# A change to a kernel

A Trainium2 kernel in Tile for eight cores. Each change is traced through the code before it is run; then its result is given, and at the end why.

## The inputs

From the reference program:

~~~python
kernel_name = 'mk_adj_ffn_d1_adj_r2_af4866'
~~~

The reference program's inputs, by name, type and shape, before any split over the cores:

~~~text
x: bfloat16 [4096, 128]
adj: bfloat16 [4096, 4096]
L0_gnn_h0: bfloat16 [4096, 128]
L0_gnn_a: bfloat16 [256, 1]
L0_gnn_temp: bfloat16 [5]
L0_ffn_gamma: bfloat16 [128]
L0_ffn_beta: bfloat16 [128]
L0_ffn_Wr: bfloat16 [128, 8]
L0_ffn_br: bfloat16 [8]
L0_ffn_W1: bfloat16 [8, 128, 256]
L0_ffn_b1: bfloat16 [8, 256]
L0_ffn_W2: bfloat16 [8, 256, 128]
L0_ffn_b2: bfloat16 [8, 128]
~~~

## The kernel

This version passes the check below.

~~~python
from concourse import mybir
F32 = mybir.dt.float32
BF = mybir.dt.bfloat16
ACTF = mybir.ActivationFunctionType
ALU = mybir.AluOpType
GROUPS = [list(range(8))]
EPS = 1e-5
THRESH = 1e-6
NPRE = 3
def input_shard_spec():
    rows = ("core_a", "core_b", "hbm")
    return {
        "x": (rows, None),
        "adj": (rows, None),
        "L0_gnn_h0": (rows, None),
    }
class Pinned:
    def __init__(self, tc, eng):
        self._tc, self._eng = tc, eng
    def __getattr__(self, name):
        fn = getattr(self._eng, name)
        def call(*a, **k):
            ins = fn(*a, **k)
            self._tc.keep_in_program_order(ins)
            return ins
        return call
def gather(tc, every, mine, after_send=None):
    with tc.collective(replica_groups=GROUPS, shared_outs=[every], sems=1) as cc:
        inc = cc.remote_dma_broadcast_einops(every, mine, remote_sem=cc.sems[0], repeat="R p c -> S p R c")
        if after_send is not None:
            after_send()
        cc.wait_inc(cc.sems[0], inc, acquire=[every])
def kernel(tc, ins, outs):
    nc = tc.nc
    G = nc.gpsimd
    V, S, T, SP = (Pinned(tc, e) for e in (nc.vector, nc.scalar, nc.tensor, nc.sync))
    x_d, adj_d, h0_d = ins["x"], ins["adj"], ins["L0_gnn_h0"]
    out_d = outs[0]
    with tc.sbuf_pool(name="c", bufs=1) as cp, tc.sbuf_pool(name="w", bufs=2) as wp, \
            tc.psum_pool(name="ps", bufs=1) as pp:
        x = cp.tile([128, 4, 128], BF, name="x")
        SP.dma_start(out=x[:], in_=x_d[:, :].rearrange("(p t) f -> p t f", t=4))
        adj = cp.tile([128, 8, 4, 512], BF, name="adj")
        adj_v = adj_d[:, :].rearrange("(p t) (r c) -> p t r c", t=4, r=8)
        for r in range(NPRE):
            SP.dma_start(out=adj[:, r], in_=adj_v[:, :, r, :])
        a2 = cp.tile([128, 2], BF, name="a2")
        S.dma_start(out=a2[:], in_=ins["L0_gnn_a"][:, :].rearrange("(k f) o -> f (k o)", k=2))
        temp = cp.tile([128, 5], BF, name="temp")
        S.dma_start(out=temp[:], in_=ins["L0_gnn_temp"][:].partition_broadcast(128))
        S.preload_act_table_set("natural_log_exp_and_others")
        idf = cp.tile([128, 128], F32, name="idf")
        idb = cp.tile([128, 128], BF, name="idb")
        ones = cp.tile([128, 128], BF, name="ones")
        b2 = cp.tile([128, 128], BF, name="b2")
        wwp = cp.tile([128, 4, 128], BF, name="wwp")
        V.memset(idb[:], 0.0)
        G.affine_select(out=idb[:], in_=idb[:], compare_op=ALU.not_equal, fill=1.0, base=0,
                        pattern=[[-1, 128]], channel_multiplier=1)
        epst = cp.tile([128, 4], F32, name="epst")
        V.memset(epst[:, 0:1], EPS)
        V.memset(epst[:, 2:4], -0.5)
        V.memset(ones[:], 1.0)
        V.memset(idf[:], 0.0)
        G.affine_select(out=idf[:], in_=idf[:], compare_op=ALU.not_equal, fill=1.0, base=0,
                        pattern=[[-1, 128]], channel_multiplier=1)
        V.memset(b2[:], 0.0)
        V.memset(wwp[:], 0.0)
        minef = cp.tile([128, 266], F32, name="minef")
        mine = minef[:].bitcast(BF)
        mine_x = mine[:, 0:516].rearrange("p (t c) -> p t c", t=4)
        everyf = cp.tile([128, 8, 266], F32, name="everyf")
        every = everyf[:].bitcast(BF)
        ev1 = every[:, :, 0:516].rearrange("p r (t c) -> p r t c", t=4)
        evq = every[:, :, 516:524].rearrange("p r (t c) -> p r t c", t=4)
        evC = everyf[:, :, 262:266]
        pT = cp.tile([128, 32, 512], BF, name="pT")
        pts = {}
        def flip(g):
            r, h = g // 2, g % 2
            pt = pp.tile([128, 2, 512], BF, name="pt", bufs=3)
            av = adj[:, r].rearrange("p t (q m) -> p t q m", m=4)
            for k in range(2):
                for t in range(4):
                    T.transpose(pt[:, k, t * 128:(t + 1) * 128], av[:, t, :, 2 * h + k], idb[:])
            pts[g] = pt
        def warm(n):
            scratch = pp.tile([128, 512], F32, name="ms")
            for _ in range(n):
                T.matmul(scratch[:], lhsT=idb[:], rhs=wwp[:].rearrange("p t c -> p (t c)"), start=True, stop=True)
        def stash(g):
            S.activation(pT[:, 2 * g:2 * g + 2], pts[g][:], ACTF.Copy)
            pts[g] = None
        iot = cp.tile([128, 2, 8], F32, name="iot")
        for e in range(8):
            V.memset(iot[:, :, e], float(e))
        xT = cp.tile([128, 512], BF, name="xT")
        psx = pp.tile([128, 4, 128], BF, name="ms")
        for t in range(4):
            T.transpose(psx[:, t], x[:, t], idb[:])
        S.activation(xT[:], psx[:].rearrange("p t c -> p (t c)"), ACTF.Copy)
        st = cp.tile([128, 4, 6], F32, name="st")
        mv = cp.tile([128, 4, 2], F32, name="mv")
        for t in range(4):
            V.bn_stats(out=st[:, t], in_=x[:, t])
        for t in range(4):
            V.bn_aggr(out=mv[:, t], in_=st[:, t])
        rstd = cp.tile([128, 4], F32, name="rstd")
        S.activation(rstd[:], mv[:, :, 1], ACTF.Ln, bias=epst[:, 0:1])
        S.activation(rstd[:], rstd[:], ACTF.Exp, scale=-0.5)
        psf = pp.tile([128, 5, 2], F32, name="ms")
        T.matmul(psf[:, 4], lhsT=ones[:], rhs=a2[:], start=True, stop=True)
        for t in range(4):
            T.matmul(psf[:, t], lhsT=xT[:, t * 128:(t + 1) * 128], rhs=a2[:], start=True, stop=True)
        flip(0)
        sa = cp.tile([128, 2], F32, name="sa")
        fn = cp.tile([128, 2, 4], F32, name="fn")
        V.tensor_copy(sa[:], psf[:, 4])
        for k in (1, 0):
            V.scalar_tensor_tensor(fn[:, k], mv[:, :, 0], sa[:, k:k + 1], psf[:, 0:4, k], ALU.mult, ALU.subtract)
        V.tensor_tensor(fn[:], fn[:], rstd[:].unsqueeze(1).to_broadcast([128, 2, 4]), ALU.mult)
        B2b = mine_x[:, :, 128]
        S.activation(B2b, fn[:, 1], ACTF.Exp, scale=-0.2)
        S.activation(minef[:, 262:266], fn[:, 1], ACTF.Exp, scale=-0.8)
        flip(1)
        sc = cp.tile([128, 4], F32, name="sc")
        B2 = cp.tile([128, 4], F32, name="B2")
        bq = cp.tile([128, 4], F32, name="bq")
        mine_q = mine[:, 516:524].rearrange("p (t c) -> p t c", t=4)
        V.tensor_tensor(sc[:], rstd[:], B2b, ALU.mult)
        for t in range(4):
            V.tensor_scalar(mine_x[:, t, 0:128], x[:, t], mv[:, t, 0:1], sc[:, t:t + 1], ALU.subtract, ALU.mult)
            if t == 0:
                V.tensor_tensor(bq[:], B2b, B2b, ALU.mult)
                V.tensor_copy(B2[:], B2b)
            if t == 1:
                V.tensor_copy(mine_q[:, :, 0], bq[:])
            if t == 2:
                V.tensor_tensor(mine_q[:, :, 1], bq[:], mine_q[:, :, 0], ALU.subtract)
        def release():
            tc.keep_in_program_order(G.memset(adj[:, NPRE, 0, 0:2], 0.0))
        gather(tc, everyf[:], minef[:], release)
        for r in range(NPRE, 8):
            SP.dma_start(out=adj[:, r], in_=adj_v[:, :, r, :])
        h0 = cp.tile([128, 4, 128], BF, name="h0")
        SP.dma_start(out=h0[:], in_=h0_d[:, :].rearrange("(p t) f -> p t f", t=4))
        w1 = cp.tile([128, 8, 256], BF, name="w1")
        SP.dma_start(out=w1[:], in_=ins["L0_ffn_W1"][:, :, :].rearrange("e d h -> d e h"))
        w2 = cp.tile([128, 8, 2, 128], BF, name="w2")
        SP.dma_start(out=w2[:], in_=ins["L0_ffn_W2"][:, :, :].rearrange("e (p k) d -> p e k d", k=2))
        b1 = cp.tile([128, 8, 2], BF, name="b1")
        SP.dma_start(out=b1[:], in_=ins["L0_ffn_b1"][:, :].rearrange("e (p k) -> p e k", k=2))
        SP.dma_start(out=b2[0:8], in_=ins["L0_ffn_b2"][:, :])
        gb = cp.tile([128, 2], BF, name="gb")
        SP.dma_start(out=gb[:, 0:1], in_=ins["L0_ffn_gamma"][:].unsqueeze(1))
        SP.dma_start(out=gb[:, 1:2], in_=ins["L0_ffn_beta"][:].unsqueeze(1))
        wr = cp.tile([128, 8], BF, name="wr")
        SP.dma_start(out=wr[:], in_=ins["L0_ffn_Wr"][:, :])
        br = cp.tile([128, 8], BF, name="br")
        SP.dma_start(out=br[:], in_=ins["L0_ffn_br"][:].partition_broadcast(128))
        stash(0)
        flip(2)
        stash(1)
        psr = pp.tile([128, 512], F32, name="ms")
        for t in range(4):
            T.matmul(psr[:, t * 128:(t + 1) * 128], lhsT=fn[:, 0, t:t + 1].to_broadcast([128, 128]), rhs=idf[:],
                     start=True, stop=True)
        R = cp.tile([128, 512], BF, name="R")
        S.activation(R[:], psr[:], ACTF.Exp, scale=-0.8)
        S.preload_act_table_set("gelu_and_others")
        stash(2)
        for g in range(3, 2 * NPRE):
            flip(g)
            stash(g)
        coe = cp.tile([128, 5], F32, name="coe")
        om = cp.tile([128, 5], F32, name="om")
        S.activation(coe[:], temp[:], ACTF.Tanh, scale=0.5)
        V.tensor_scalar(om[:], coe[:], -0.5, 0.5, ALU.mult, ALU.add)
        V.tensor_scalar(coe[:], coe[:], 0.5, 0.5, ALU.mult, ALU.add)
        c01 = cp.tile([128, 2], F32, name="c01")
        V.tensor_tensor(c01[:, 0:1], om[:, 1:2], coe[:, 0:1], ALU.mult)
        V.tensor_tensor(c01[:, 1:2], om[:, 1:2], om[:, 0:1], ALU.mult)
        xl = cp.tile([128, 4, 128], F32, name="xl")
        for t in range(4):
            V.tensor_scalar(xl[:, t], x[:, t], mv[:, t, 0:1], rstd[:, t:t + 1], ALU.subtract, ALU.mult)
        acc = [pp.tile([128, 2, 512], F32, name=f"acc{h}") for h in range(2)]
        sqs = {}
        def weigh(g):
            r, h = g // 2, g % 2
            tmp = wp.tile([128, 2, 512], BF, name="tmp", bufs=3)
            for k in range(2):
                V.tensor_scalar(tmp[:, k], R[:], evC[:, r, 2 * h + k:2 * h + k + 1], 1.0, ALU.mult, ALU.max)
            dst = pT[:, 2 * g:2 * g + 2]
            V.tensor_tensor(dst, tmp[:], dst if pts[g] is None else pts[g][:], ALU.mult)
            sq = wp.tile([128, 2, 512], BF, name="sq", bufs=3)
            S.activation(sq[:], dst, ACTF.Square)
            sqs[g] = sq
        def prop(g, t):
            for k in range(2):
                j = 2 * g + k
                T.matmul(acc[t // 2][:, t % 2, 0:129], lhsT=pT[:, j, t * 128:(t + 1) * 128], rhs=ev1[:, j // 4, j % 4],
                         start=(j == 0), stop=(j == 31), skip_group_check=True)
        def squares(g, t):
            for k in range(2):
                j = 2 * g + k
                T.matmul(acc[t // 2][:, t % 2, 129:131], lhsT=sqs[g][:, k, t * 128:(t + 1) * 128],
                         rhs=evq[:, j // 4, j % 4], start=False, stop=(j == 31), skip_group_check=True)
        for g in range(16):
            if 2 * NPRE <= g + 2 < 16:
                flip(g + 2)
            weigh(g)
            if g >= 1:
                for t in range(4):
                    prop(g - 1, t)
            if g >= 2:
                for t in range(4):
                    squares(g - 2, t)
        for t in range(4):
            prop(15, t)
        for t in range(4):
            squares(14, t)
            squares(15, t)
        rl = cp.tile([128, 4], F32, name="rl")
        rs = cp.tile([128, 4], F32, name="rs")
        ncc = cp.tile([128, 4], F32, name="ncc")
        u = cp.tile([128, 4, 128], F32, name="u")
        vt = cp.tile([128, 4, 128], F32, name="vt")
        feat = cp.tile([128, 4, 128], F32, name="feat")
        featb = [cp.tile([128, 256], BF, name=f"featb{h}") for h in range(2)]
        every2 = [cp.tile([128, 8, 256], BF, name=f"every2{h}") for h in range(2)]
        s2 = cp.tile([128, 4], F32, name="s2")
        hv = [slice(0, 2), slice(2, 4)]
        for h in range(2):
            V.reciprocal(rl[:, hv[h]], acc[h][:, :, 128])
        for t in range(4):
            S.activation(u[:, t], acc[t // 2][:, t % 2, 0:128], ACTF.Copy, scale=rl[:, t:t + 1])
        for h in range(2):
            V.tensor_reduce(s2[:, hv[h]], acc[h][:, :, 129:131], mybir.AxisListType.X, ALU.add)
        for h in range(2):
            V.scalar_tensor_tensor(rs[:, hv[h]], s2[:, hv[h]], 0.5, rl[:, hv[h]], ALU.mult, ALU.mult)
        V.tensor_tensor(rs[:], rs[:], rl[:], ALU.mult)
        V.tensor_scalar(ncc[:], rs[:], om[:, 2:3], None, ALU.subtract)
        for h in range(2):
            s = hv[h]
            for t in (2 * h, 2 * h + 1):
                V.scalar_tensor_tensor(vt[:, t], xl[:, t], ncc[:, t:t + 1], u[:, t], ALU.mult, ALU.subtract)
            V.tensor_scalar(feat[:, s], vt[:, s], THRESH, -THRESH, ALU.min, ALU.max)
            V.tensor_tensor(feat[:, s], feat[:, s], vt[:, s], ALU.subtract)
            for t in (2 * h, 2 * h + 1):
                S.activation(featb[h][:, (t % 2) * 128:(t % 2) * 128 + 128], feat[:, t], ACTF.Copy,
                             scale=B2[:, t:t + 1])
            gather(tc, every2[h][:], featb[h][:])
        warm(16)
        kk = cp.tile([128, 4], F32, name="kk")
        base = cp.tile([128, 4, 128], F32, name="base")
        alpha = cp.tile([128, 4], F32, name="alpha")
        x2 = cp.tile([128, 4, 128], F32, name="x2")
        V.tensor_scalar(kk[:], rs[:], coe[:, 1:2], c01[:, 0:1], ALU.mult, ALU.add)
        V.tensor_scalar(alpha[:], kk[:], coe[:, 3:4], None, ALU.mult)
        V.tensor_scalar(alpha[:], alpha[:], -1.0, coe[:, 1:2], ALU.mult, ALU.add)
        V.tensor_tensor(alpha[:], alpha[:], rl[:], ALU.mult)
        V.scalar_tensor_tensor(base[:], h0[:], c01[:, 1:2], x[:], ALU.mult, ALU.add)
        for t in range(4):
            V.scalar_tensor_tensor(base[:, t], feat[:, t], kk[:, t:t + 1], base[:, t], ALU.mult, ALU.add)
        gbf = cp.tile([128, 2], F32, name="gbf")
        V.tensor_scalar(gbf[:, 0:1], gb[:, 0:1], (1.0 + EPS) ** -0.5, None, ALU.mult)
        V.tensor_copy(gbf[:, 1:2], gb[:, 1:2])
        wrf = cp.tile([128, 8], F32, name="wrf")
        V.tensor_copy(wrf[:], wr[:])
        acc2 = [pp.tile([128, 2, 512], F32, name=f"acc{h}") for h in range(2)]
        def prop2(t, hj):
            for r in range(8):
                for m in (0, 1):
                    j = 4 * r + 2 * hj + m
                    T.matmul(acc2[t // 2][:, t % 2, 0:128], lhsT=pT[:, j, t * 128:(t + 1) * 128],
                             rhs=every2[hj][:, r, m * 128:(m + 1) * 128],
                             start=(hj == 0 and r == 0 and m == 0), stop=(hj == 1 and r == 7 and m == 1))
        xc = cp.tile([128, 4, 128], F32, name="xc")
        xnf = cp.tile([128, 512], F32, name="xnf")
        xnb = cp.tile([128, 512], BF, name="xnb")
        ww = cp.tile([128, 4, 8], F32, name="ww")
        y = cp.tile([128, 4, 128], F32, name="y")
        outb = [cp.tile([128, 256], BF, name=f"outb{h}") for h in range(2)]
        allo = [cp.tile([128, 8, 256], BF, name=f"allo{h}") for h in range(2)]
        st2 = cp.tile([128, 4, 6], F32, name="st2")
        mv2 = cp.tile([128, 4, 2], F32, name="mv2")
        rstd2 = cp.tile([128, 4], F32, name="rstd2")
        lg = cp.tile([128, 4, 8], F32, name="lg")
        m8 = cp.tile([128, 4, 8], F32, name="m8")
        dd = cp.tile([128, 4], F32, name="dd")
        mi = cp.tile([128, 4, 8], mybir.dt.uint32, name="mi")
        mif = cp.tile([128, 4, 2], F32, name="mif")
        e1 = cp.tile([128, 4, 8], F32, name="e1")
        e2 = cp.tile([128, 4, 8], F32, name="e2")
        wwT = cp.tile([128, 512], BF, name="wwT")
        def norm(h):
            s = slice(2 * h, 2 * h + 2)
            for t in (2 * h, 2 * h + 1):
                V.scalar_tensor_tensor(x2[:, t], acc2[h][:, t % 2, 0:128], alpha[:, t:t + 1], base[:, t],
                                       ALU.mult, ALU.subtract if False else ALU.add)
                V.bn_stats(out=st2[:, t], in_=x2[:, t])
                V.bn_aggr(out=mv2[:, t], in_=st2[:, t])
            V.tensor_scalar(rstd2[:, s], mv2[:, s, 1], EPS * EPS / (1.0 + EPS), None, ALU.add)
            G.tensor_tensor(rstd2[:, s], rstd2[:, s], epst[:, 2:4], ALU.pow)
            for t in (2 * h, 2 * h + 1):
                V.tensor_scalar(xc[:, t], x2[:, t], mv2[:, t, 0:1], rstd2[:, t:t + 1], ALU.subtract, ALU.mult)
        def turn(h):
            pxt = pp.tile([128, 256], F32, name="ms")
            for t in (2 * h, 2 * h + 1):
                T.transpose(pxt[:, (t % 2) * 128:(t % 2) * 128 + 128], xc[:, t], idf[:])
            c = slice(256 * h, 256 * h + 256)
            S.activation(xnb[:, c], pxt[:], ACTF.Identity, scale=gbf[:, 0:1], bias=gbf[:, 1:2])
            V.tensor_scalar(xnf[:, c], pxt[:], gbf[:, 0:1], gbf[:, 1:2], ALU.mult, ALU.add)
        def route_mm(h):
            plg = pp.tile([128, 2, 8], F32, name="ms")
            for t in (2 * h, 2 * h + 1):
                T.matmul(plg[:, t % 2], lhsT=xnf[:, t * 128:(t + 1) * 128], rhs=wrf[:], start=True, stop=True)
            return plg
        def route(h, plg):
            s = slice(2 * h, 2 * h + 2)
            V.tensor_tensor(lg[:, s], plg[:], br[:].unsqueeze(1).to_broadcast([128, 2, 8]), ALU.add)
            for t in (2 * h, 2 * h + 1):
                V.max(out=m8[:, t], in_=lg[:, t])
            for t in (2 * h, 2 * h + 1):
                V.max_index(out=mi[:, t], in_max=m8[:, t], in_values=lg[:, t])
            V.tensor_tensor(dd[:, s], m8[:, s, 0], m8[:, s, 1], ALU.subtract)
            S.activation(dd[:, s], dd[:, s], ACTF.Tanh, scale=0.5)
            V.tensor_copy(mif[:, s], mi[:, s, 0:2])
            V.tensor_tensor(e1[:, s], iot[:], mif[:, s, 0:1].to_broadcast([128, 2, 8]), ALU.is_equal)
            V.tensor_tensor(e2[:, s], iot[:], mif[:, s, 1:2].to_broadcast([128, 2, 8]), ALU.is_equal)
            V.tensor_tensor(ww[:, s], e1[:, s], e2[:, s], ALU.add)
            V.tensor_tensor(e1[:, s], e1[:, s], e2[:, s], ALU.subtract)
            V.scalar_tensor_tensor(e1[:, s], e1[:, s], 0.5, dd[:, s].unsqueeze(2).to_broadcast([128, 2, 8]),
                                   ALU.mult, ALU.mult)
            V.scalar_tensor_tensor(ww[:, s], ww[:, s], 0.5, e1[:, s], ALU.mult, ALU.add)
            V.tensor_copy(wwp[:, s, 0:8], ww[:, s])
        def bias2(h):
            c = slice(256 * h, 256 * h + 256)
            pw = pp.tile([128, 256], BF, name="ms")
            for t in (2 * h, 2 * h + 1):
                T.transpose(pw[:, (t % 2) * 128:(t % 2) * 128 + 128], wwp[:, t], idb[:])
            V.tensor_copy(wwT[:, c], pw[:])
            pb = pp.tile([128, 2, 128], F32, name="ms")
            for t in (2 * h, 2 * h + 1):
                T.matmul(pb[:, t % 2], lhsT=wwT[:, t * 128:(t + 1) * 128], rhs=b2[:], start=True, stop=True)
            V.tensor_tensor(x2[:, 2 * h:2 * h + 2], x2[:, 2 * h:2 * h + 2], pb[:], ALU.add)
        hs, yps = {}, {}
        def mm1(h, e):
            hs[h, e] = []
            for k in range(2):
                p = pp.tile([128, 512], F32, name="pt", bufs=3)
                wv = w1[:, e].rearrange("d (q m) -> d q m", m=2)[:, :, k]
                T.matmul(p[:, 0:256], lhsT=wv, rhs=xnb[:, 256 * h:256 * h + 256], start=True, stop=True)
                hh = wp.tile([128, 256], BF, name=f"h{k}", bufs=4)
                S.activation(hh[:], p[:, 0:256], ACTF.Gelu, bias=b1[:, e, k:k + 1])
                hs[h, e].append(hh)
        def mm2(h, e):
            if e % 4 == 0:
                yps[h, e // 4] = pp.tile([128, 4, 2, 128], F32, name=f"acc{e // 4}")
            yp = yps[h, e // 4][:, e % 4]
            for t in range(2):
                for k in range(2):
                    T.matmul(yp[:, t], lhsT=hs[h, e][k][:, t * 128:t * 128 + 128], rhs=w2[:, e, k],
                             start=(k == 0), stop=(k == 1))
        def add(h, e):
            yp = yps[h, e // 4][:, e % 4]
            for t in (2 * h, 2 * h + 1):
                prev = x2[:, t] if e == 0 else y[:, t]
                dst = outb[h][:, (t % 2) * 128:(t % 2) * 128 + 128] if e == 7 else y[:, t]
                V.scalar_tensor_tensor(dst, yp[:, t % 2], ww[:, t, e:e + 1], prev, ALU.mult, ALU.add)
        out_v = out_d[:, :].rearrange("(r p t) f -> p r (t f)", r=8, t=4)
        def finish(h):
            gather(tc, allo[h][:], outb[h][:])
            SP.dma_start(out=out_v[:, :, 256 * h:256 * h + 256], in_=allo[h][:])
        for t in (0, 1):
            prop2(t, 0)
        for t in (0, 1):
            prop2(t, 1)
        norm(0)
        prop2(2, 0)
        prop2(3, 0)
        prop2(2, 1)
        turn(0)
        prop2(3, 1)
        norm(1)
        mm1(0, 0)
        plg0 = route_mm(0)
        mm1(0, 1)
        mm1(0, 2)
        route(0, plg0)
        mm2(0, 0)
        bias2(0)
        turn(1)
        add(0, 0)
        mm1(0, 3)
        mm2(0, 1)
        add(0, 1)
        plg1 = route_mm(1)
        route(1, plg1)
        mm1(0, 4)
        mm2(0, 2)
        add(0, 2)
        bias2(1)
        todo = [(0, e) for e in range(3, 8)] + [(1, e) for e in range(8)]
        for i, u_ in enumerate(todo):
            if i + 2 < len(todo):
                mm1(*todo[i + 2])
            mm2(*u_)
            add(*u_)
            if u_[1] == 7:
                finish(u_[0])
~~~

## The check

Each version is built for the chip and then run in the instruction-level simulator with its race detector on. The run must end, and the outputs must be finite and agree with the reference within bounds. A version can fail by a data race, a semaphore race, a deadlock, NaN or inf, wrong values, a read of memory that it has not written, or a refusal by the build. The simulator fills memory that was never written with NaN and refuses most reads of bytes that still belong to an earlier tile. Tile gives a tile its slot at its first write; tiles of one tag take their slots in the order in which the code first writes them, while other ready work may be reordered; a deadlock over slots is found when the kernel is built.

## Change 1, to the kernel above

~~~diff
--- before.py
+++ after.py
@@ -30,6 +30,12 @@
         if after_send is not None:
             after_send()
         cc.wait_inc(cc.sems[0], inc, acquire=[every])
+def gather2(tc, every, mine):
+    with tc.collective(replica_groups=GROUPS, shared_outs=every, sems=2) as cc:
+        incs = [cc.remote_dma_broadcast_einops(e, m, remote_sem=sem, repeat="R p c -> S p R c")
+                for e, m, sem in zip(every, mine, cc.sems)]
+        for e, inc, sem in zip(every, incs, cc.sems):
+            cc.wait_inc(sem, inc, acquire=[e])
 def kernel(tc, ins, outs):
     nc = tc.nc
     G = nc.gpsimd
@@ -88,8 +94,11 @@
             scratch = pp.tile([128, 512], F32, name="ms")
             for _ in range(n):
                 T.matmul(scratch[:], lhsT=idb[:], rhs=wwp[:].rearrange("p t c -> p (t c)"), start=True, stop=True)
-        def stash(g):
-            S.activation(pT[:, 2 * g:2 * g + 2], pts[g][:], ACTF.Copy)
+        def stash(g, vec=False):
+            if vec:
+                V.tensor_copy(pT[:, 2 * g:2 * g + 2], pts[g][:])
+            else:
+                S.activation(pT[:, 2 * g:2 * g + 2], pts[g][:], ACTF.Copy)
             pts[g] = None
         iot = cp.tile([128, 2, 8], F32, name="iot")
         for e in range(8):
@@ -167,22 +176,24 @@
                      start=True, stop=True)
         R = cp.tile([128, 512], BF, name="R")
         S.activation(R[:], psr[:], ACTF.Exp, scale=-0.8)
+        flip(3)
+        stash(2, True)
+        flip(4)
+        xl = cp.tile([128, 4, 128], F32, name="xl")
+        for t in range(4):
+            V.tensor_scalar(xl[:, t], x[:, t], mv[:, t, 0:1], rstd[:, t:t + 1], ALU.subtract, ALU.mult)
+        stash(3, True)
+        flip(5)
         S.preload_act_table_set("gelu_and_others")
-        stash(2)
-        for g in range(3, 2 * NPRE):
-            flip(g)
-            stash(g)
         coe = cp.tile([128, 5], F32, name="coe")
         om = cp.tile([128, 5], F32, name="om")
+        c01 = cp.tile([128, 2], F32, name="c01")
         S.activation(coe[:], temp[:], ACTF.Tanh, scale=0.5)
-        V.tensor_scalar(om[:], coe[:], -0.5, 0.5, ALU.mult, ALU.add)
-        V.tensor_scalar(coe[:], coe[:], 0.5, 0.5, ALU.mult, ALU.add)
-        c01 = cp.tile([128, 2], F32, name="c01")
-        V.tensor_tensor(c01[:, 0:1], om[:, 1:2], coe[:, 0:1], ALU.mult)
-        V.tensor_tensor(c01[:, 1:2], om[:, 1:2], om[:, 0:1], ALU.mult)
-        xl = cp.tile([128, 4, 128], F32, name="xl")
-        for t in range(4):
-            V.tensor_scalar(xl[:, t], x[:, t], mv[:, t, 0:1], rstd[:, t:t + 1], ALU.subtract, ALU.mult)
+        def coefficients():
+            V.tensor_scalar(om[:], coe[:], -0.5, 0.5, ALU.mult, ALU.add)
+            V.tensor_scalar(coe[:], coe[:], 0.5, 0.5, ALU.mult, ALU.add)
+            V.tensor_tensor(c01[:, 0:1], om[:, 1:2], coe[:, 0:1], ALU.mult)
+            V.tensor_tensor(c01[:, 1:2], om[:, 1:2], om[:, 0:1], ALU.mult)
         acc = [pp.tile([128, 2, 512], F32, name=f"acc{h}") for h in range(2)]
         sqs = {}
         def weigh(g):
@@ -209,6 +220,8 @@
             if 2 * NPRE <= g + 2 < 16:
                 flip(g + 2)
             weigh(g)
+            if g == 4:
+                coefficients()
             if g >= 1:
                 for t in range(4):
                     prop(g - 1, t)
@@ -249,7 +262,7 @@
             for t in (2 * h, 2 * h + 1):
                 S.activation(featb[h][:, (t % 2) * 128:(t % 2) * 128 + 128], feat[:, t], ACTF.Copy,
                              scale=B2[:, t:t + 1])
-            gather(tc, every2[h][:], featb[h][:])
+        gather2(tc, [e[:] for e in every2], [f[:] for f in featb])
         warm(16)
         kk = cp.tile([128, 4], F32, name="kk")
         base = cp.tile([128, 4, 128], F32, name="base")
@@ -297,8 +310,10 @@
             s = slice(2 * h, 2 * h + 2)
             for t in (2 * h, 2 * h + 1):
                 V.scalar_tensor_tensor(x2[:, t], acc2[h][:, t % 2, 0:128], alpha[:, t:t + 1], base[:, t],
-                                       ALU.mult, ALU.subtract if False else ALU.add)
+                                       ALU.mult, ALU.add)
+            for t in (2 * h, 2 * h + 1):
                 V.bn_stats(out=st2[:, t], in_=x2[:, t])
+            for t in (2 * h, 2 * h + 1):
                 V.bn_aggr(out=mv2[:, t], in_=st2[:, t])
             V.tensor_scalar(rstd2[:, s], mv2[:, s, 1], EPS * EPS / (1.0 + EPS), None, ALU.add)
             G.tensor_tensor(rstd2[:, s], rstd2[:, s], epst[:, 2:4], ALU.pow)
@@ -343,7 +358,7 @@
             pb = pp.tile([128, 2, 128], F32, name="ms")
             for t in (2 * h, 2 * h + 1):
                 T.matmul(pb[:, t % 2], lhsT=wwT[:, t * 128:(t + 1) * 128], rhs=b2[:], start=True, stop=True)
-            V.tensor_tensor(x2[:, 2 * h:2 * h + 2], x2[:, 2 * h:2 * h + 2], pb[:], ALU.add)
+            V.tensor_tensor(y[:, 2 * h:2 * h + 2], y[:, 2 * h:2 * h + 2], pb[:], ALU.add)
         hs, yps = {}, {}
         def mm1(h, e):
             hs[h, e] = []
@@ -383,29 +398,37 @@
         turn(0)
         prop2(3, 1)
         norm(1)
-        mm1(0, 0)
+        for e in range(3):
+            mm1(0, e)
         plg0 = route_mm(0)
-        mm1(0, 1)
-        mm1(0, 2)
-        route(0, plg0)
         mm2(0, 0)
-        bias2(0)
-        turn(1)
-        add(0, 0)
         mm1(0, 3)
         mm2(0, 1)
-        add(0, 1)
-        plg1 = route_mm(1)
-        route(1, plg1)
         mm1(0, 4)
         mm2(0, 2)
+        route(0, plg0)
+        add(0, 0)
+        add(0, 1)
+        turn(1)
+        mm1(0, 5)
+        mm2(0, 3)
         add(0, 2)
-        bias2(1)
-        todo = [(0, e) for e in range(3, 8)] + [(1, e) for e in range(8)]
+        mm1(0, 6)
+        mm2(0, 4)
+        add(0, 3)
+        bias2(0)
+        todo = [(0, e) for e in range(5, 8)] + [(1, e) for e in range(8)]
         for i, u_ in enumerate(todo):
             if i + 2 < len(todo):
                 mm1(*todo[i + 2])
             mm2(*u_)
+            if i == 0:
+                plg1 = route_mm(1)
+                add(0, 4)
+            if u_ == (1, 0):
+                route(1, plg1)
+            if u_ == (1, 4):
+                bias2(1)
             add(*u_)
             if u_[1] == 7:
                 finish(u_[0])
~~~

### Trace

1. The diff in order, without judgement.
- New `gather2`: one collective, two shared outputs, `sems=2`, two broadcasts, then two waits.
- `stash(g, vec=False)`: an optional VectorE copy from `pts[g]` (PSUM tag `pt`) to `pT`.
- Middle section: stashes 2 and 3 move to V, flips 3, 4, 5 are re-ordered, stashes 4 and 5 vanish, and `xl` moves up.
- The `om`/`coe`/`c01` arithmetic moves into `coefficients()`, called at `g == 4`.
- The two feature gathers become one `gather2` after the `h` loop.
- `norm`: its loop is split in three, and `ALU.subtract if False else ALU.add` becomes `ALU.add`.
- `bias2` adds `pb` to `y`, not `x2`.
- The tail order of `mm1`, `mm2`, `add`, `route`, `turn`, `bias2` changes, and `todo` starts at `(0, 5)`. Tags touched: `ms`, `pt`, `acc0`, `acc1`, `h0`, `h1`.

2. `gather2` semaphores. `zip(every, mine, cc.sems)` pairs `every2[0]`, `featb[0]`, sem 0 and then `every2[1]`, `featb[1]`, sem 1. Can an increment of one broadcast satisfy the other's wait? The waits are `cc.wait_inc(sem, inc, acquire=[e])`, zipped over the same order, so each wait has its own semaphore and its own count. The Trainium skill warns that two DMAs in flight on one semaphore can fill each other's count; that form is absent here.

3. `gather2` dependencies. Both broadcasts read `featb`, whose writers are the `S.activation(featb[h]...)` calls, all earlier in code. Nothing writes `featb` later. Neither `every2` tile has a local writer, and each has its own `bufs=1` name. Could a core wait before sending? Both sends, in the comprehension, precede both `cc.wait_inc` calls, and no send depends on either of these two waits, so they close no cycle across cores. The reads in `prop2` follow `acquire=[e]` for each buffer. The body of `tc.collective` is not printed; the printed call uses a list for `shared_outs`, as `gather` does.

4. Slots of `pt` (three banks). Flips 0, 1, 2 fill slots 0, 1, 2. `flip(3)` needs slot 0, freed by `stash(0)` on S, already issued. `flip(4)` needs slot 1, freed by `stash(1)` on S. `flip(5)` needs slot 2, freed by `stash(2, True)` on V, which waits for `flip(2)` and the V work ahead of it. At `g = 4`, `flip(6)` needs the slot of flip 3, freed by `stash(3, True)`. At `g = 5`, `flip(7)` needs the slot of flip 4, freed by `weigh(4)` one trip earlier on V. At `g = 13`, `flip(15)` needs flip 12, read by `weigh(12)`. No cycle.

5. Who now fills `pT` for groups 4 and 5? `weigh` multiplies by `dst if pts[g] is None else pts[g][:]`. Since `pts[4]` and `pts[5]` are still tiles, the product reads PSUM and writes `pT`. For g = 0 to 3, `pts[g] = None` sends it to the stashed data. No unwritten `pT` is read. The operand is legal: `tmp` is in SBUF, so there is one PSUM tensor input, and PSUM reads may be of any dtype. The V copy also reads bf16 from PSUM and writes SBUF.

6. Are flips 3 to 5 on loaded data? Group 5 has `r = 2`, below `NPRE = 3`, so those loads precede the gather. `flip(6)` takes `r = 3`, loaded by the later `SP.dma_start`, a tracked dependency.

7. `coefficients()`. First readers: `om[:, 2:3]` in `ncc`, `coe[:, 1:2]` in `kk`, `c01` in `kk` and `base`, all after the 16-trip loop. The call at `g == 4` precedes them on V, and `coe` is written by the S Tanh beforehand. Within the function `om` is made from the raw tanh before `coe` is overwritten, as previously. `xl` needs `mv` and `rstd`, both written long before.

8. `norm`. Each `t` still writes `x2`, then `st2`, then `mv2`; the split changes interleaving only. The operation was already `add`.

9. Bias placement. `add(h, 0)` starts from `x2` and writes `y`; `add(h, 7)` writes `outb`. For h = 0, V runs add 0, 1, 2, 3, then `bias2(0)`, then 4 to 7. For h = 1, `bias2(1)` comes at `u_ == (1, 4)`, after `add(1, 3)` and before `add(1, 4)`. So the bias enters once and `y` is already written. Is any add lost, with `todo` starting at 5? `mm2(0, 4)` is explicit and `add(0, 4)` runs at `i == 0`; e = 5, 6, 7 follow. All eight occur once.

10. Router weights. `add(0, 0)` follows `route(0, plg0)`. `route(1, plg1)` runs at `(1, 0)` before `add(1, 0)`. `bias2(0)` and `bias2(1)` read `wwp` after the respective routes.

11. Tag `ms`, one slot. Order of first writes in the tail: pxt(0), plg0, pxt(1), pw(0), pb(0), plg1, pw(1), pb(1). plg0 waits for S and V reading pxt(0), both ahead. pxt(1) waits for the first V op of `route(0)`, which needs no other `ms` tile than plg0. S runs gelus up to (0, 4) before the route Tanh; gelu (0, 4) reuses the `h0`/`h1` slot of (0, 0), freed by `mm2(0, 0)`, earlier on T. plg1 waits for the `bias2(0)` add, which needs matmuls already issued on T. plg1 then stays until trip 3; trips 1 and 2 write no `ms` tile. No deadlock.

12. The four `h0`/`h1` slots. `mm1(0, 5)` needs `mm2(0, 1)`; `mm1(0, 6)` needs `mm2(0, 2)`; at i = 0 `mm1(0, 7)` needs `mm2(0, 3)`; at i = 1 `mm1(1, 0)` needs `mm2(0, 4)`; the last, `mm1(1, 7)` at i = 8, needs `mm2(1, 3)` of i = 6. Each precedes on T.

13. Tags `acc0` and `acc1`. `mm2(0, 0)` needs `norm(0)` to have read `acc2[0]`; `mm2(0, 4)` needs `norm(1)`, ahead on V. `mm2(1, 0)` needs add 0 to 3, and `mm2(1, 4)` needs add 4 to 7, all earlier. Each `yps` tile holds two experts per 2 KiB bank. Does `mm2(0, 1)`, now ahead of `add(0, 0)`, spoil expert 0? Its `start` clears written-bits but not data, and expert 0's groups have ended, so values stay. Bank-level tracking orders V's read after T's write, so no bank conflict follows.

14. Weighing: no fault survives. The riskiest new access is the remote write into two buffers of one collective, closed in the printed lines by `cc.wait_inc(sem, inc, acquire=[e])` with separate semaphores. Space is unchanged: no new tile is added, and PSUM remains 3 + 1 + 4 = 8 banks. The bias order alters only fp32 rounding. The forecast is that the version passes.

Verdict before the run: it passes the check (chance of passing: 90 in 100).

### Result

The version passed the check.

## Why change 1 passed

A near version deadlocked:

~~~text
concourse.bass_interp.DeadlockException: Deadlock detected!
Tile ms_1104 (needed by I-1105, InstMatmult from kernel.py::23) is waiting for a slot of tag 'ms' (without tag= or offset=, a tile's tag is its name) of pool 'ps' (bufs=1); all of that tag's slots are held by ms_1086.
If the tiles on a line above must be live at the same time, raise bufs= for their tag or give some of them another tag.
Core 0, ins I-1106, InstMatmult from kernel.py::23 deadlocked waiting for instruction I-1105, InstMatmult from kernel.py::23 to start in instruction I-1106
[cut]
~~~

From that version to this one:

~~~diff
--- before.py
+++ after.py
@@ -414,5 +414,4 @@
         mm2(0, 3)
         add(0, 2)
-        plg1 = route_mm(1)
         mm1(0, 6)
         mm2(0, 4)
@@ -425,4 +424,5 @@
             mm2(*u_)
             if i == 0:
+                plg1 = route_mm(1)
                 add(0, 4)
             if u_ == (1, 0):
~~~

Tag `ms` has one PSUM slot, and all of T and V run in program order through `Pinned`. The place that could most easily break is the life of `plg1`: `route_mm(1)` writes it, and only `route(1, plg1)` at `u_ == (1, 0)` reads it and so frees the slot. Any `ms` tile first written on T between those two points blocks T.

This version issues `plg1 = route_mm(1)` at `i == 0`, after `bias2(0)` has written `pw` and `pb`. The next `ms` tile is `pw` of `bias2(1)` at `(1, 4)`, after the route.

The near version issued it after `add(0, 2)`, ahead of `bias2(0)`. The message says `ms_1104`, needed by matmul I-1105, waits for a slot held by `ms_1086`. The message does not give the names, but the code fixes them: in the near version `pw` of `bias2(0)` is the only `ms` tile first written before its predecessor's reader, and that predecessor is `plg1`. So `ms_1086` is `plg1` and `ms_1104` is `pw`, with I-1105 and I-1106 its two transposes. The numbers agree if each tile and instruction takes one: 2 matmuls of `route_mm(1)`, 8 for `mm1(0, 6)`, 5 for `mm2(0, 4)` and 2 for `add(0, 3)` fill 1087 to 1103.

The cycle is then: the `pw` transpose needs `plg1` freed; `route(1, plg1)` stands on V behind `V.tensor_copy(wwT[:, c], pw[:])`; that copy needs the transpose. The rule that decides it is in the message: with `bufs=1`, two tiles of a tag cannot be live together. The program order that closes the cycle is in the code.

On a chip. No chip run of this version is shown, and a pass in the simulator leaves that open.

The trace in hindsight. The forecast was right. Step 11 decided it: it lists the first writes of `ms` in the tail as pxt(0), plg0, pxt(1), pw(0), pb(0), plg1, pw(1), pb(1), and finds that no `ms` tile is written in trips 1 and 2 while plg1 waits for trip 3. The code gives the same order and trips.

Step 14 called the remote writes the riskiest access; the near run puts the thin margin in step 11. Step 3 left the body of `tc.collective` as not printed; the pass settles that doubt for the simulator only.

To carry over. When expert, router and bias work is re-ordered around a one-slot PSUM tag with engines held in program order, list that tag's first writes and check that each tile's last reader stands ahead of everything that needs the next tile.
